# A change to a kernel

A Trainium2 kernel in raw Bass. Each change is traced through the code before it is run; then its result is given, and at the end why.

## The inputs

From the reference program:

~~~python
kernel_name = 'mk_conv_preact_d4_conv_nhwc192_r2_9f517b'
~~~

The reference program's inputs, by name, type and shape:

~~~text
x: float32 [4, 32, 32, 96]
L0_conv_in_proj_weight: float32 [384, 96]
L0_conv_out_proj_weight: float32 [96, 192]
L0_conv_x_proj_weight: float32 [4, 44, 192]
L0_conv_dt_projs_weight: float32 [4, 192, 12]
L0_conv_dt_projs_bias: float32 [4, 192]
L0_conv_A_logs: float32 [768, 16]
L0_conv_Ds: float32 [768]
L0_conv_out_norm_weight: float32 [192]
L0_conv_out_norm_bias: float32 [192]
L2_conv_in_proj_w: float32 [384, 96]
L2_conv_in_proj_b: float32 [384]
L2_conv_conv_w: float32 [192, 1, 3, 3]
L2_conv_conv_b: float32 [192]
L2_conv_x_proj_w: float32 [38, 192]
L2_conv_dt_proj_w: float32 [192, 6]
L2_conv_dt_proj_b: float32 [192]
L2_conv_A_log: float32 [192, 16]
L2_conv_Ds: float32 [192]
L2_conv_ln_g: float32 [192]
L2_conv_ln_b: float32 [192]
L2_conv_out_proj_w: float32 [96, 192]
L2_conv_out_proj_b: float32 [96]
L3_conv_in_proj_weight: float32 [384, 96]
L3_conv_out_proj_weight: float32 [96, 192]
L3_conv_x_proj_weight: float32 [4, 44, 192]
L3_conv_dt_projs_weight: float32 [4, 192, 12]
L3_conv_dt_projs_bias: float32 [4, 192]
L3_conv_A_logs: float32 [768, 16]
L3_conv_Ds: float32 [768]
L3_conv_out_norm_weight: float32 [192]
L3_conv_out_norm_bias: float32 [192]
~~~

## The kernel

This version passes the check below. Parts that the changes do not touch are left out, as marked.

~~~python
from contextlib import ExitStack, contextmanager
import concourse.bass as bass
from concourse import mybir
F32 = mybir.dt.float32
BF16 = mybir.dt.bfloat16
ALU = mybir.AluOpType
ACT = mybir.ActivationFunctionType
B, H, W, C = 4, 32, 32, 96
L = H * W
DI = 192
NS = 16
HALF = 512
BLK = 64
NBLK = DI // BLK
NP = NS // 2
RING = 3
# ... lines 17 to 27 left out
def group_norm(nc, name, x_cm, g_cm, group_mean):
    with cleared(nc) as (ctx, sems):
        def sb(n, shape):
            return ctx.enter_context(nc.sbuf_tensor(f"{name}_{n}", shape, F32))
# ... lines 32 to 50 left out
        def _(dve):
            done = [0]
            def chained(ins):
                done[0] += 1
                ins.then_inc(dve_step, 1)
# ... lines 56 to 85 left out
        def _(act):
            act.preload_act_table_set("natural_log_exp_and_others")
            act.wait_ge(dve_step, n_stats + 5)
            nc.scalar.activation(logv[:, :], vare[:, :], ACT.Ln).then_inc(logs, 1)
            act.wait_ge(logs, 1)
            nc.scalar.activation(rstd[:, :], logv[:, :], ACT.Exp, scale=-0.5).then_inc(roots, 1)
class Weights:
    def __init__(self, nc, ctx, name):
# ... lines 94 to 96 left out
        self.loaded = ctx.enter_context(nc.semaphore(f"{name}_loaded"))
    def sb(self, n, shape):
        return self.ctx.enter_context(self.nc.sbuf_tensor(f"{self.name}_{n}", shape, F32))
def motif_layer(nc, x_cm, g_cm, ident, cols, ahead):
    with cleared(nc) as (ctx, sems):
        def sb(n, shape=(128, W, C)):
            return ctx.enter_context(nc.sbuf_tensor(f"motif_{n}", list(shape), F32))
# ... lines 104 to 140 left out
        def _(act):
            for k in range(banks_in):
                a, z = k * per_bank, min((k + 1) * per_bank, W)
                act.wait_ge(turned, k + 1)
                nc.scalar.copy(f[:, a:z, :], ps[:, k % 8, 0:(z - a) * C]).then_inc(f_ready, 1)
            act.wait_ge(dve_step, early_steps)
            for n, (t, rows, chans) in enumerate(maps):
# ... lines 148 to 151 left out
                nc.scalar.activation(r[:, rows, chans], t[:, rows, chans], ACT.Identity,
                                     bias=up[:, :]).then_inc(lifted, 1)
                act.wait_ge(lifted, n + 1)
                nc.scalar.activation(r[:, rows, chans], r[:, rows, chans], ACT.Identity,
                                     bias=down[:, :]).then_inc(rounded, 1)
        @block.sync
        def _(sp):
# ... lines 159 to 162 left out
            for w in ahead:
                sp.wait_ge(w.cleared, len(w.clears))
                for to, src in w.loads:
                    sp.dma_start(to, src).then_inc(w.loaded, 16)
# ... lines 167 to 169 left out
        def _(dve):
            done = [0]
            def chained(ins):
                done[0] += 1
                ins.then_inc(dve_step, 1)
                dve.wait_ge(dve_step, done[0])
            def half_product(n, a, b):
                t, rows, chans = maps[n]
                nc.vector.scalar_tensor_tensor(out=t[:, rows, chans], in0=a, scalar=0.5, in1=b, op0=ALU.mult,
                                               op1=ALU.mult).then_inc(halved, 1)
            def floored(n):
                t, rows, chans = maps[n]
# ... lines 182 to 219 left out
            def edge_sums(edge, view, own, right, diag, cross, base):
                for n, (pe_, po_) in enumerate(((right, own), (own, right), (diag, own), (own, diag), (cross, own))):
                    to = view(edge, n)
# ... lines 223 to 230 left out
            for k, n in enumerate((0, 1, 2, 1, 0, 3, 0, 1, 4)):
                ki, kj = divmod(k, 3)
                rows, chans = (slice(None), 5, slice(ki, ki + 2), slice(kj, kj + C - 2)), (slice(None), 5, slice(None), slice(kj, kj + 2))
# ... lines 234 to 239 left out
            for k in range(banks_out):
                dve.wait_ge(back, k + 1)
                xs = x_v[:, :, k * back_bank:(k + 1) * back_bank].rearrange("p q w -> p w q")
                nc.vector.tensor_tensor(xs, xs, ps[0:C, k % 8, :].rearrange("p (w q) -> p w q", w=back_bank),
                                        ALU.add).then_inc(added, 1)
# ... lines 245 to 248 left out
SIDE = 64
FINISH = {("z", 0): (0, 1), ("z", 1): (2, 3), ("shift", 0): (12, 13), ("cent", 0): (14, 16), ("cent", 1): (18, 20),
          ("var", 0): (23, 25), ("out", 0): (27, 29)}
PREPARE = [{("u", 0): (5, 6), ("u", 1): (8, 9), ("bc", 0): (10, 11), ("dt", 0): (22, 24), ("dt", 1): (30, 31),
            ("dt", 2): (32, 33), ("sum", 0): (34, 35), ("u", 2): (36, 37), ("sum", 1): (39, 40), ("sum", 2): (42, 43)},
           {("u", 0): (4, 5), ("u", 1): (7, 8), ("bc", 0): (10, 11), ("dt", 0): (14, 16), ("dt", 1): (18, 20),
            ("dt", 2): (22, 24), ("u", 2): (26, 27), ("sum", 0): (28, 29), ("sum", 1): (31, 32), ("sum", 2): (36, 37)}]
ACT_SOFTPLUS = [{("exp", 0): 28, ("log", 0): 29, ("one", 0): 30, ("less", 0): 31, ("relu", 0): 33, ("exp", 1): 36,
                 ("log", 1): 37, ("one", 1): 38, ("less", 1): 39, ("exp", 2): 39, ("log", 2): 40, ("relu", 1): 41,
                 ("one", 2): 41, ("less", 2): 42, ("relu", 2): 44},
                {("exp", 0): 21, ("log", 0): 22, ("one", 0): 23, ("less", 0): 24, ("relu", 0): 26, ("exp", 1): 27,
                 ("log", 1): 28, ("one", 1): 29, ("less", 1): 30, ("relu", 1): 32, ("exp", 2): 33, ("log", 2): 34,
                 ("one", 2): 35, ("less", 2): 36, ("relu", 2): 38}]
POOL_GAP = [{29: 0, 36: 1, 39: 2}, {22: 0, 28: 1, 34: 2}]
# ... lines 263 to 276 stand in the diff
        self.at = {(r, f): {(key, i): n for n, (_, key, i) in enumerate(side_uses(r, f))}
                   for r, f in ((0, False), (0, True), (1, False))}
        first, later, second = (len(self.at[k]) for k in ((0, False), (0, True), (1, False)))
        self.second, self.image = second, later + second
        self.first_image = len(HEAD_SIDES)
        self.later_images = self.first_image + first + second - self.image
    def base(self, b, r, first):
        if first:
            return self.first_image + (len(self.at[0, False]) if r else 0)
# ... lines 286 to 308 left out
def cross_scan_layer(nc, name, x_cm, g_cm, ident, given, eps):
    DIRS, NT = 2, TURN_TILES
    NJ = DIRS * NBLK // 2
    bank = SideBank()
    with cleared(nc) as (ctx, sems):
        def sb(n, shape, dt=F32):
            return ctx.enter_context(nc.sbuf_tensor(f"{name}_{n}", shape, dt))
# ... lines 316 to 327 left out
        eps_col = sb("eps_col", [128, 1])
# ... lines 329 to 333 left out
        dbl = sb("dbl", [128, 2, L])
        sq_a, sq_b, gate_a, gate_b, y_a, y_b, more = (
            sb(n, [128, L]) for n in ("sq_a", "sq_b", "gate_a", "gate_b", "y_a", "y_b", "more"))
        e_of, l_of = (y_a, sq_a, gate_a), (y_b, sq_b, gate_b)
        delta = sb("delta", [128, NJ, L])
        du_01 = sb("du_01", [128, NJ - 1, L])
        du = [du_01[:, 0, :], du_01[:, 1, :], u[:, NJ - 1, :]]
# ... lines 341 to 348 left out
        y_ps = ctx.enter_context(nc.psum_tensor(f"{name}_y_ps", [128, 3, HALF], F32))
        row_ps = ctx.enter_context(nc.psum_tensor(f"{name}_row_ps", [128, L], F32))
        work_ps = ctx.enter_context(nc.psum_tensor(f"{name}_work_ps", [128, L], F32))
        side_ps = ctx.enter_context(nc.psum_tensor(f"{name}_side_ps", [128, HALF], F32))
# ... lines 353 to 366 left out
        class Turn:
            def __init__(self, b, r, first):
# ... lines 369 to 375 left out
                self.next_order = 1 - r
                self.done_image = b - 1 if self.finish else None
            def use(self, key, i):
                return self.table[key, i] + self.base
        class Head:
            next, next_image, next_order, done_image, finish = 0, 0, 0, None, False
            sides = HEAD_SIDES
            def use(self, key, i):
                return [(k, h) for _, k, h in HEAD_SIDES].index((key, i))
        class Tail:
            done_image, finish = B - 1, True
            sides = TAIL_SIDES
            base = bank.base(B, 0, False)
            def use(self, key, i):
                return self.base + [(k, h) for _, k, h in TAIL_SIDES].index((key, i))
        def over_turns(eng, turn):
            for r in range(2):
                turn(Turn(0, r, True))
            with eng.Fori(1, B) as b:
                for r in range(2):
# ... lines 396 to 401 stand in the diff
        @block.sync
        def _(sp):
            def copy_block(n, q):
                j, half = q // 2, q % 2
                rows = slice(half * BLK, half * BLK + BLK)
                if isinstance(n, int) and n == 0:
                    sp.wait_ge(sp_du, j + 1)
                else:
                    sp.wait_ge(delta_ready, n * NJ + j + 1)
                for side in range(2):
                    to = slice(side * BLK, side * BLK + BLK)
                    sp.dma_start(delta2[to, q, :], delta[rows, j, :]).then_inc(delta2_in[q], 16)
                    sp.dma_start(du2[to, q, :], du[j][rows, :]).then_inc(du2_in[q], 16)
            def store_bc(turn):
                wait_side(sp, turn.use(("bc", 0), 1))
                for d in range(DIRS):
                    sp.dma_start(bc_dram[turn.next_order, d, :, :],
                                 dbl[SIDE * d:SIDE * d + 2 * NS, turn.next_order, :]).then_inc(bc_stored, 16)
            def load_b(G, order, g):
# ... lines 421 to 423 left out
                for h in range(2):
                    row = p + NP * h
                    sp.dma_start(b_rows[h * BLK:(h + 1) * BLK, g % 2, :],
                                 bc_dram[order, d, row:row + 1, :].to_broadcast([BLK, L])).then_inc(b_in[g % 2], 16)
            def load_c(number, G, order, g):
# ... lines 429 to 432 left out
                for h in range(2):
                    row = NS + p + NP * h
                    sp.dma_start(c_rows[h * BLK:(h + 1) * BLK, g % 2, :],
                                 bc_dram[order, d, row:row + 1, :].to_broadcast([BLK, L])).then_inc(c_in[g % 2], 16)
# ... lines 437 to 468 left out
        def _(pe):
# ... lines 470 to 478 left out
            def side(turn, key, i):
                kind, j = key
                n, s = turn.use(key, i), slice(i * HALF, (i + 1) * HALF)
                rows = 128
                if kind == "u":
                    parts = [(w_u[:, j * 128:(j + 1) * 128], g_half(turn.next_image, turn.next_order, i))]
                elif kind == "bc":
                    wait_side(pe, turn.use(("u", 1), 1))
                    k = turn.next_order * 2
                    parts = [(w_bc_a[:, k:k + 2, :], u[:, 0, s]), (w_bc_b[:, k:k + 2, :], u[0:BLK, 1, s])]
                elif kind == "dt":
                    wait_side(pe, turn.use(("bc", 0), 1))
                    parts = [(w_dt[:, turn.next_order, j * 128:(j + 1) * 128], dbl[:, turn.next_order, s])]
                elif kind == "sum":
                    pe.wait_ge(sp_relu, turn.next * NJ + j + 1)
                    parts = [(ident, e_of[j][:, s]), (minus_w[:, :], l_of[j][:, s]), (ident, delta[:, j, s])]
                elif kind == "z":
                    parts = [(w_z[:, j * 128:(j + 1) * 128], g_half(turn.done_image, 0, i))]
                elif kind == "shift":
                    pe.wait_ge(silued, 2 * turn.done_image + 2)
                    rows, parts = C, [(w_ob_a[:, :], gate_a[:, s]), (w_ob_b[:, :], gate_b[0:BLK, s])]
                elif kind == "cent":
                    pe.wait_ge(y_out, 6 * turn.done_image + 6)
                    if j == 0:
                        parts = [(cent_w[:, :], y_a[:, s]), (less_w[0:BLK, :], y_b[0:BLK, s])]
                    else:
                        rows, parts = BLK, [(less_w[:, 0:BLK], y_a[:, s]), (cent_w[0:BLK, 0:BLK], y_b[0:BLK, s])]
                elif kind == "var":
                    wait_side(pe, turn.use(("cent", 1), 1))
# ... lines 508 to 516 stand in the diff
                    nc.tensor.matmul(bank, ident[0:C, :], g_cm[:, 0:HALF], start=True, stop=True)
            def y_half(t, o, i):
                src = read[:, t % READS, :] if isinstance(t, int) else t
                if o == 0:
                    return src[:, i * HALF:(i + 1) * HALF]
                return src.rearrange("p (w h) -> p h w", h=H)[:, i * (H // 2):(i + 1) * (H // 2), :]
            def turn_of(turn):
                o, number = turn.r, turn.number
                for t, (d, p, c) in enumerate(tiles):
                    for at, key, i in turn.sides:
                        if at == t:
# ... lines 528 to 532 left out
                    for i in range(2):
                        m = nc.tensor.matmul(y_ps[i * BLK:(i + 1) * BLK, c, :], fold[:, :], y_half(t, o, i),
                                             start=first, stop=last, skip_group_check=True)
                    m.then_inc(y_added, 1)
                    if t in SKIP_AT:
                        k = SKIP_AT.index(t)
                        rows, j = ((0, 0), (BLK, 0), (0, 1))[k]
                        for i in range(2):
                            nc.tensor.matmul(y_ps[i * BLK:(i + 1) * BLK, k, :],
                                             skip_diag[rows:rows + BLK, o, j, rows:rows + BLK],
                                             y_half(u[rows:rows + BLK, j, :], o, i), start=False, stop=False,
                                             skip_group_check=True)
            for _, key, i in HEAD_SIDES:
                side(Head(), key, i)
                keep_busy(y_ps[:, 2, :], FILL_AFTER.get((key, i), FILL))
            over_turns(pe, turn_of)
# ... lines 549 to 555 stand in the diff
            act.wait_ge(weights, 16 * len(loads))
            nc.scalar.activation(a_neg[:, :, :, :], a_neg[:, :, :, :], ACT.Exp).then_inc(consts, 1)
            act.wait_ge(consts, 1)
            nc.scalar.mul(a_neg[:, :, :, :], a_neg[:, :, :, :], -1.0).then_inc(consts, 1)
            act.wait_ge(consts, 2)
            act.wait_ge(set_up, n_setup)
# ... lines 562 to 567 stand in the diff
                        if j == 0:
                            act.wait_ge(sp_du, turn.next * NJ * 2 - NJ)
# ... lines 570 to 604 stand in the diff
                e, l = e_of[j], l_of[j]
                if kind == "exp":
                    act.wait_ge(sp_abs, 2 * n + 2)
                    nc.scalar.activation(e[:, :], e[:, :], ACT.Exp, scale=-1.0).then_inc(sp_exp, 1)
                elif kind == "log":
                    act.wait_ge(sp_exp, n + 1)
                    if j == 1 and turn.finish:
                        act.wait_ge(x_added, turn.done_image + 2)
                    nc.scalar.activation(l[:, :], e[:, :], ACT.Ln, bias=1.0).then_inc(sp_log, 1)
                elif kind == "one":
                    act.wait_ge(sp_exp, n + 1)
                    if j > 0 or not isinstance(turn, Head):
                        act.wait_ge(sp_gap, n)
                    nc.scalar.activation(more[:, :], e[:, :], ACT.Identity, bias=1.0).then_inc(sp_one, 1)
                elif kind == "less":
                    act.wait_ge(sp_one, n + 1)
                    nc.scalar.activation(more[:, :], more[:, :], ACT.Identity, bias=minus_col[:, :]).then_inc(sp_less, 1)
                else:
                    act.wait_ge(sp_gap, n + 1)
                    nc.scalar.activation(l[:, :], l[:, :], ACT.Relu).then_inc(sp_relu, 1)
            def silu(turn):
                wait_side(act, turn.use(("z", 1), 1))
                nc.scalar.activation(gate_a[:, :], gate_a[:, :], ACT.Silu).then_inc(silued, 1)
                nc.scalar.activation(gate_b[0:BLK, :], gate_b[0:BLK, :], ACT.Silu).then_inc(silued, 1)
                act.preload_act_table_set("natural_log_exp_and_others")
            def root(turn):
                wait_side(act, turn.use(("var", 0), 1))
                nc.scalar.activation(sq_a[:, :], sq_a[:, :], ACT.Exp, scale=-0.5).then_inc(rooted, 1)
            def take_y(image):
                act.wait_ge(y_added, (image + 1) * 2 * NT + SUM0)
                for i, s in halves():
                    for c, to in enumerate((y_a[0:BLK, s], y_a[BLK:128, s], y_b[0:BLK, s])):
                        nc.scalar.copy(to, y_ps[i * BLK:(i + 1) * BLK, c, :]).then_inc(y_out, 1)
                act.wait_ge(y_out, 6 * (image + 1))
                act.sem_inc(y_free, 1)
            def copy_b(number, G, g):
                act.wait_ge(b_in[g % 2], (number * (GROUPS // 2) + g // 2 + 1) * 32)
                act.wait_ge(scanned, (G - 1) * NBLK + 2 + SCAN0)
                nc.scalar.copy(row_ps[:, :], b_rows[:, g % 2, :]).then_inc(b_ready, 1)
            def turn_of(turn):
                o, number = turn.r, turn.number
                for t, (d, p, c) in enumerate(tiles):
# ... lines 647 to 654 left out
                    to = work_ps if c == 2 else decay[:, c, :]
# ... lines 656 to 687 left out
        def _(pool):
# ... lines 689 to 694 left out
            def add_x(turn):
                wait_side(pool, turn.use(("out", 0), 1))
                xs = x_cm[:, bass.ts(turn.done_image, L)]
                nc.gpsimd.tensor_tensor(xs, xs, sq_b[0:C, :], ALU.add).then_inc(x_added, 1)
# ... lines 699 to 722 left out
            def form_du(j):
                wait_side(pool, Head().use(("sum", j), 1))
                nc.gpsimd.tensor_tensor(du[j], delta[:, j, :], u[:, j, :], ALU.mult).then_inc(sp_du, 1)
# ... lines 726 to 734 left out
        def _(dve):
# ... lines 736 to 740 left out
            def setup(ins):
                n[0] += 1
                ins.then_inc(set_up, 1)
            setup(nc.vector.memset(mean_w[:, :], 1.0 / DI))
            setup(nc.vector.memset(less_w[:, :], -1.0 / DI))
            setup(nc.vector.memset(eps_col[:, :], eps))
            setup(nc.vector.memset(minus_col[:, :], -1.0))
            setup(nc.vector.tensor_tensor(fold[:, :], ident[:, 0:BLK], ident[:, BLK:128], ALU.add))
            dve.wait_ge(weights, 16 * len(loads))
            for o in range(2):
                setup(nc.vector.tensor_tensor(skip_sum[:, o, :], skip_w[:, o, 0, :], skip_w[:, o, 1, :], ALU.add))
# ... lines 752 to 761 left out
            setup(nc.vector.tensor_tensor(cent_w[:, :], ident, less_w[:, :], ALU.add))
            assert n[0] == n_setup, n[0]
            def finish_side(turn, key, i):
                kind, j = key
                use, s = turn.use(key, i), slice(i * HALF, (i + 1) * HALF)
                done = turn.done_image
# ... lines 768 to 786 stand in the diff
                if p == 0:
                    dve.wait_ge(du2_in[d * NBLK + c], (number + 1) * PER_BLOCK)
                if c == 0:
                    dve.wait_ge(b_ready, number * GROUPS + g + 1 + READY0)
                to = row_ps if c == 1 else work_ps
                if c == 0:
                    dve.wait_ge(scanned, T + SCAN0)
                nc.vector.tensor_tensor(to[:, :], du2[:, d * NBLK + c, :], row_ps[:, :], ALU.mult).then_inc(injected, 1)
                dve.wait_ge(injected, (number * GROUPS + g) * 2 + c + 1 + INJECT0)
                return to
            def turn_of(turn):
                number = turn.number
                for t, (d, p, c) in enumerate(tiles):
                    T, g = number * NT + t, t // NBLK
                    for at, key, i in turn.sides:
                        if at == t - DVE_LAG and key[0] in ("sum", "cent", "shift", "out"):
# ... lines 803 to 805 left out
                    else:
                        by, fed = work_ps, state[:, c, :]
# ... lines 808 to 811 left out
                    nc.vector.tensor_tensor_scan(state[:, c, way], by[:, way], fed[:, way], 0.0, ALU.mult,
                                                 ALU.add).then_inc(scanned, 1)
# ... lines 814 to 828 left out
class Stage:
# ... lines 830 to 834 left out
        self.sides = sorted((t, key, i) for table in tables for key, ts in table.items() for i, t in enumerate(ts))
        self.index = {(key, i): before + n for n, (_, key, i) in enumerate(self.sides)}
        self.end = before + len(self.sides)
    def use(self, key, i):
        return self.index[key, i]
def conv_weights(nc, ctx, name, hbm, rank):
# ... lines 841 to 854 left out
    w.conv_b = [w.sb(f"conv_b{j}", [128, 2]) for j in range(2)]
    w.out_bias = w.sb("out_bias", [C, 1])
# ... lines 857 to 866 left out
    for i in range(2):
        to = slice(i * BLK, (i + 1) * BLK)
# ... lines 869 to 876 left out
def conv_scan_layer(nc, name, x_cm, g_cm, ident, given, eps):
    NT, NJ, SLOTS = CONV_TILES, 2, NBLK + 1
# ... lines 879 to 882 left out
    head, turns, tail = stages[0], stages[1:-1], stages[-1]
    with cleared(nc) as (ctx, sems):
        def sb(n, shape, dt=F32):
            return ctx.enter_context(nc.sbuf_tensor(f"{name}_{n}", shape, dt))
# ... lines 887 to 898 left out
        eps_col = sb("eps_col", [128, 1])
# ... lines 900 to 903 left out
        conv_b, out_bias, loads, weights = given.conv_b, given.out_bias, given.loads, given.loaded
# ... lines 905 to 907 left out
        dbl = sb("dbl", [SIDE, L])
        def pair(n):
            return sb(f"{n}_a", [128, L]), sb(f"{n}_b", [128, HALF])
        u, delta, du, e_of, l_of, gate, y = (pair(n) for n in ("u", "delta", "du", "e", "l", "gate", "y"))
        more = sb("more", [128, L])
        more_of = (more[:, :], more[:, 0:HALF])
        sq_a = sb("sq_a", [128, L])
        sq_b = sb("sq_b", [128, L])
# ... lines 916 to 923 left out
        y_ps = ctx.enter_context(nc.psum_tensor(f"{name}_y_ps", [128, 3, HALF], F32))
        b_ps = [ctx.enter_context(nc.psum_tensor(f"{name}_b_ps{i}", [128, L], F32)) for i in range(2)]
        side_ps = ctx.enter_context(nc.psum_tensor(f"{name}_side_ps", [128, HALF], F32))
        (set_up, consts, side_ready, side_free, conved_s, u_ready, sp_abs, sp_exp, sp_log, sp_one,
         sp_less, sp_gap, sp_relu, sp_du, decay_ready, scanned, injected, b_ready,
         multiplied, y_added, bc_stored, b_in, y_free, y_out, rooted, silued, gated, x_added) = (
            sem(s) for s in (
                "set_up", "consts", "side_ready", "side_free", "conved", "u_ready", "sp_abs",
                "sp_exp", "sp_log", "sp_one", "sp_less", "sp_gap", "sp_relu", "sp_du", "decay_ready",
                "scanned", "injected", "b_ready", "multiplied", "y_added", "bc_stored", "b_in", "y_free", "y_out", "rooted",
                "silued", "gated", "x_added"))
        delta2_in = [sem(f"delta2_in{q}") for q in range(NBLK)]
        du2_in = [sem(f"du2_in{q}") for q in range(NBLK)]
        c_in = [sem(f"c_in{d}") for d in range(2)]
        per_block = (16 * 2, 16 * 2, 16 * 4)
# ... lines 939 to 944 stand in the diff
            return (image * NBLK + q) % SLOTS
        block = ctx.enter_context(nc.Block())
        tiles = [(p, c) for p in range(NP) for c in range(NBLK)]
        n_setup = 4 + 1 + 2 + 2 + 2 + 2 + 9 + 2
        @block.sync
        def _(sp):
            def copy_rows(dst, src, image, q, done):
                for side in range(2):
                    if q < 2:
                        sp.dma_start(dst[quarter(side), slot(image, q), :], src[0][quarter(q), :]).then_inc(done, 16)
                    else:
                        for i, s in halves():
                            sp.dma_start(dst[quarter(side), slot(image, q), s], src[1][quarter(i), :]).then_inc(done, 16)
            def copy_block(image, q):
                sp.wait_ge(sp_du, image * NJ + q // 2 + 1)
# ... lines 960 to 962 left out
                copy_rows(delta2, delta, image, q, delta2_in[q])
                if was >= 0:
                    sp.wait_ge(injected, was * NT + NT - NBLK + last + 1 + INJECT0)
                copy_rows(du2, du, image, q, du2_in[q])
            def store_bc(stage):
                wait_side(sp, stage.use(("bc", 0), 0))
                sp.dma_start(bc_dram[stage.next, :, :], dbl[0:2 * NS, :]).then_inc(bc_stored, 16)
            def load_b(image, g):
                G = image * NP + g
# ... lines 972 to 976 left out
            def load_c(image, g):
                G = image * NP + g
# ... lines 979 to 1007 left out
        def _(pe):
# ... lines 1009 to 1014 left out
            def side(stage, key, i):
                kind, j = key
                n, s = stage.use(key, i), slice(i * HALF, (i + 1) * HALF)
                folded, parts = False, []
                rows = 128
                if kind == "u":
                    rows = (128, BLK)[j]
                    parts = [(w_u[:, j * 128:j * 128 + rows], g_half(stage.next, s))]
                elif kind == "conv":
                    wait_side(pe, stage.use(("u", 1), 1))
                    folded = True
                    parts = [[(conv_diag[:, k, :], padded_b[:, k // 3 + h * H // 2:k // 3 + (h + 1) * H // 2,
                                                           k % 3:k % 3 + W]) for h in range(2)] for k in range(9)]
                elif kind == "bc":
                    pe.wait_ge(u_ready, (stage.next + 1) * 2)
                    folded = True
                    parts = [[(w_bc_a[:, :], u[0][:, t]) for _, t in halves()],
                             [(w_bc_b[quarter(h), :], u[1][quarter(h), :]) for h in range(2)]]
                elif kind == "dt":
                    wait_side(pe, stage.use(("bc", 0), 0))
                    if j == 0:
                        parts = [(w_dt[:, 0:128], dbl[:, s])]
                    else:
                        folded = True
                        parts = [[(w_dt[:, 128:128 + BLK], dbl[:, t]) for _, t in halves()]]
                elif kind == "sum":
                    pe.wait_ge(sp_relu, stage.next * NJ + j + 1)
                    parts = [(ident, e_of[j][:, s]), (minus_w[:, :], l_of[j][:, s]), (ident, delta[j][:, s])]
                elif kind == "z":
                    if j == 0:
                        parts = [(w_z[:, 0:128], g_half(stage.done, s))]
                    else:
                        folded = True
                        parts = [[(w_z[:, 128:128 + BLK], g_half(stage.done, t)) for _, t in halves()]]
                elif kind == "shift":
                    pe.wait_ge(silued, 2 * stage.done + 2)
                    rows, parts = C, [(w_ob_a[:, :], gate[0][:, s]), (w_ob_b[quarter(i), :], gate[1][quarter(i), :])]
                elif kind == "cent":
                    pe.wait_ge(y_out, 5 * stage.done + 5)
                    if j == 0:
                        parts = [(cent_w[:, :], y[0][:, s]), (less_w[quarter(i), :], y[1][quarter(i), :])]
                    else:
                        folded = True
                        parts = [[(less_w[:, 0:BLK], y[0][:, t]) for _, t in halves()],
                                 [(cent_w[quarter(h), quarter(h)], y[1][quarter(h), :]) for h in range(2)]]
                elif kind == "var":
                    wait_side(pe, stage.use(("cent", 1), 0))
# ... lines 1062 to 1075 stand in the diff
                    nc.tensor.matmul(bank, ident[0:C, :], g_cm[:, 0:HALF], start=True, stop=True)
            for _, key, i in head.sides:
                side(head, key, i)
                keep_busy(y_ps[:, 2, :], FILL_AFTER.get((key, i), FILL))
            for turn in turns:
                number = turn.number
                for t, (p, c) in enumerate(tiles):
                    for at, key, i in turn.sides:
                        if at == t:
# ... lines 1085 to 1088 left out
                    for i, s in halves():
                        m = nc.tensor.matmul(y_ps[quarter(i), c, :], fold[:, :], read[:, t % READS, s],
                                             start=t < NBLK, stop=t >= NT - NBLK, skip_group_check=True)
                    m.then_inc(y_added, 1)
                    if t in SKIP_AT:
                        k = SKIP_AT.index(t)
                        for i, s in halves():
                            if k < 2:
                                lhs, rhs = skip_diag[quarter(k), 0, quarter(k)], u[0][quarter(k), s]
                            else:
                                lhs, rhs = skip_diag[quarter(i), 1, quarter(i)], u[1][quarter(i), :]
                            nc.tensor.matmul(y_ps[quarter(i), k, :], lhs, rhs, start=False, stop=False,
                                             skip_group_check=True)
# ... lines 1102 to 1108 stand in the diff
            act.wait_ge(weights, 16 * len(loads))
            nc.scalar.activation(a_neg[:, :, :], a_neg[:, :, :], ACT.Exp).then_inc(consts, 1)
            act.wait_ge(consts, 1)
            nc.scalar.mul(a_neg[:, :, :], a_neg[:, :, :], -1.0).then_inc(consts, 1)
            act.wait_ge(consts, 2)
            act.wait_ge(set_up, n_setup)
# ... lines 1115 to 1152 stand in the diff
                e, l, m = e_of[j], l_of[j], more_of[j]
                if kind == "exp":
                    act.wait_ge(sp_abs, 3 * stage.next + 2 + j)
                    nc.scalar.activation(e[:, :], e[:, :], ACT.Exp, scale=-1.0).then_inc(sp_exp, 1)
                elif kind == "log":
                    act.wait_ge(sp_exp, n + 1)
                    nc.scalar.activation(l[:, :], e[:, :], ACT.Ln, bias=1.0).then_inc(sp_log, 1)
                elif kind == "one":
# ... lines 1161 to 1163 left out
                    nc.scalar.activation(m, e[:, :], ACT.Identity, bias=1.0).then_inc(sp_one, 1)
                elif kind == "less":
                    act.wait_ge(sp_one, n + 1)
                    nc.scalar.activation(m, m, ACT.Identity, bias=minus_col[:, :]).then_inc(sp_less, 1)
                else:
                    act.wait_ge(sp_gap, n + 1)
                    nc.scalar.activation(l[:, :], l[:, :], ACT.Relu).then_inc(sp_relu, 1)
            def silu(stage):
                if stage.done is not None:
                    wait_side(act, stage.use(("z", 1), 0))
                    for g in gate:
                        nc.scalar.activation(g[:, :], g[:, :], ACT.Silu).then_inc(silued, 1)
                if stage.next is not None:
# ... lines 1177 to 1183 stand in the diff
                    act.sem_inc(side_free, 1)
                act.preload_act_table_set("natural_log_exp_and_others")
            def root(stage):
                wait_side(act, stage.use(("var", 0), 1))
                nc.scalar.activation(sq_a[:, :], sq_a[:, :], ACT.Exp, scale=-0.5).then_inc(rooted, 1)
            def take_y(image):
                act.wait_ge(y_added, (image + 1) * NT + SUM0)
                for i, s in halves():
                    for c in range(2):
                        nc.scalar.copy(y[0][quarter(c), s], y_ps[quarter(i), c, :]).then_inc(y_out, 1)
                nc.scalar.copy(y[1][:, :], y_ps[:, 2, :]).then_inc(y_out, 1)
                act.wait_ge(y_out, 5 * (image + 1))
                act.sem_inc(y_free, 1)
            def copy_b(G):
# ... lines 1198 to 1200 left out
                nc.scalar.copy(b_ps[G % 2][:, :], b_rows[:, :]).then_inc(b_ready, 1)
            def after(stage, key, i):
                if key == ("u", 1) and i == 1 and stage is head:
# ... lines 1204 to 1246 left out
        def _(pool):
            def softplus(stage, kind, j):
# ... lines 1249 to 1254 left out
                else:
                    wait_side(pool, stage.use(("sum", j), 1 - j))
                    for q in ((0, 1), (2,))[j]:
                        pool.wait_ge(du2_in[q], stage.next * per_block[q])
                    nc.gpsimd.tensor_tensor(du[j][:, :], delta[j][:, :], u[j][:, :], ALU.mult).then_inc(sp_du, 1)
            def add_x(stage):
                wait_side(pool, stage.use(("out", 0), 1))
                xs = x_cm[:, bass.ts(stage.done, L)]
                nc.gpsimd.tensor_tensor(xs, xs, sq_b[0:C, :], ALU.add).then_inc(x_added, 1)
# ... lines 1264 to 1280 left out
        def _(dve):
# ... lines 1282 to 1286 left out
            def setup(ins):
                n[0] += 1
                ins.then_inc(set_up, 1)
# ... lines 1290 to 1308 left out
            setup(nc.vector.tensor_tensor(cent_w[:, :], ident, less_w[:, :], ALU.add))
            assert n[0] == n_setup, n[0]
            dve.wait_ge(set_up, n_setup)
            def tap(image, k):
                acc = conved[:, :].rearrange("p (h w) -> p h w", w=W)
                src, wk = padded_a[:, k // 3:k // 3 + H, k % 3:k % 3 + W], conv_w[:, 0, k:k + 1]
                if k == 0:
                    dve.wait_ge(u_ready, image * 2)
                    ins = nc.vector.tensor_scalar(acc, src, wk, None, ALU.mult)
                else:
                    dve.wait_ge(conved_s, image * 9 + k)
                    ins = nc.vector.scalar_tensor_tensor(out=acc, in0=src, scalar=wk, in1=acc, op0=ALU.mult, op1=ALU.add)
                ins.then_inc(conved_s, 1)
# ... lines 1322 to 1337 stand in the diff
                row = b_ps[G % 2]
                if p == 0:
                    dve.wait_ge(du2_in[c], (number + 1) * per_block[c])
                if c == 0:
                    dve.wait_ge(b_ready, G + 2)
                to = row if c == 2 else b_ps[1 - G % 2]
                if c < 2:
                    dve.wait_ge(scanned, T + SCAN0)
                nc.vector.tensor_tensor(to[:, :], du2[:, slot(number, c), :], row[:, :], ALU.mult).then_inc(injected, 1)
                return to
            wait_side(dve, head.use(("u", 0), 1))
            for k in range(9):
                tap(0, k)
            for turn in turns:
                number = turn.number
                for t, (p, c) in enumerate(tiles):
                    T = number * NT + t
                    if turn.next is not None:
                        if t in CONV_TAPS and 0 in CONV_TAPS[t]:
                            wait_side(dve, turn.use(("u", 0), 1))
                        for k in CONV_TAPS.get(t, ()):
# ... lines 1359 to 1366 left out
                    nc.vector.tensor_tensor_scan(state[:, t % STATES, :], decay[:, t % DECAYS, :], fed[:, :], 0.0,
                                                 ALU.mult, ALU.add).then_inc(scanned, 1)
# ... lines 1369 to 1371 left out
def network(nc, hbm, out):
    with ExitStack() as ctx:
        def sb(n, shape):
            return ctx.enter_context(nc.sbuf_tensor(n, shape, F32))
# ... lines 1376 to 1381 left out
        loaded = ctx.enter_context(nc.semaphore("loaded"))
# ... lines 1383 to 1385 left out
        with ExitStack() as held:
            w0 = cross_weights(nc, held, "L0", arrays("L0"), 12)
            with nc.Block() as block:
                @block.sync
                def _(sp):
# ... lines 1391 to 1396 left out
                    for to, src in w0.loads:
                        sp.dma_start(to, src).then_inc(w0.loaded, 16)
# ... lines 1399 to 1420 left out
def _ssm_arrays(np, n, in_w, out_w, xp, dtw, dtb, a_logs, ds, norm_w, norm_b, orders, dirs):
# ... lines 1422 to 1431 left out
    bc = np.stack([np.tile(xp[k, rank:].T, (1, 4)) for k in flat], 1)
# ... lines 1433 to 1440 left out
    bias = np.zeros((orders, 128 * nj), np.float32)
# ... lines 1442 to 1454 left out
def kernel(**inputs):
# ... lines 1456 to 1462 left out
    rows = np.arange(128)
    part = np.arange(128) // 32
# ... lines 1465 to 1468 left out
        a, _ = _ssm_arrays(np, n, g("in_proj_weight"), g("out_proj_weight"), g("x_proj_weight"),
                           g("dt_projs_weight"), g("dt_projs_bias"), g("A_logs"), g("Ds"), g("out_norm_weight"),
                           g("out_norm_bias"), 2, 2)
# ... lines 1472 to 1489 left out
~~~

## The check

Each version is built for the chip and then run in the instruction-level simulator with its race detector on. The run must end, and the outputs must be finite and agree with the reference within bounds. A version can fail by a data race, a semaphore race, a deadlock, NaN or inf, wrong values, a read of memory that it has not written, or a refusal by the build. The simulator fills memory that was never written with NaN and refuses most reads of bytes that still belong to an earlier tile.

## Change 1, to the kernel above

~~~diff
--- before.py
+++ after.py
@@ -263,14 +263,15 @@
 ACT_SIDES = ("u", "bc", "dt", "sum", "z", "cent", "var")
 SILU_AT, RSTD_AT, Y_AT, ADD_AT = 10, 29, 3, 33
 SKIP_AT = (1, 2, 3)
-FILL, FILL_FIRST = 1, 2
-FILL_AFTER = {(("z", 1), 1): 4, (("var", 0), 1): 0, (("out", 0), 0): 0, (("out", 0), 1): 0, (("sum", 2), 1): 0,
-              (("sum", 1), 0): 0}
+FILL, FILL_FIRST = 0, 2
+FILL_AFTER = {(("z", 1), 1): 4, (("u", 1), 1): 1, (("bc", 0), 1): 2, (("dt", 2), 1): 2, (("sum", 0), 1): 1,
+              (("cent", 1), 1): 1}
 COPY_BELOW, COPY_ABOVE = (1, 2, 3), ((13, 13, 14), (11, 11, 12))
 def side_uses(r, finish):
     table = {**(FINISH if finish else {}), **PREPARE[r]}
     return sorted((t, key, i) for key, ts in table.items() for i, t in enumerate(ts))
 HEAD_SIDES = side_uses(1, False)
+RING = 4
 TAIL_SIDES = [s for s in side_uses(0, True) if s[1] in FINISH]
 class SideBank:
     def __init__(self):
@@ -396,6 +397,13 @@
                     turn(Turn(b, r, False))
         def wait_side(eng, n):
             eng.wait_ge(side_free, n + 2)
+        ring = (side_ps[:, :], row_ps[:, 0:HALF], row_ps[:, HALF:L], work_ps[:, 0:HALF])
+        assert len(ring) == RING
+        def place(turn, key, i):
+            if isinstance(turn, (Head, Tail)):
+                order = [(k, h) for _, k, h in turn.sides]
+                return order.index((key, i)), ring[order.index((key, i)) % RING]
+            return None, side_ps[:, :]
         block = ctx.enter_context(nc.Block())
         tiles = [(d, p, c) for d in range(DIRS) for p in range(NP) for c in range(NBLK)]
         n_setup = 4 + 1 + 2 + 4 + 4 + 2
@@ -508,9 +516,13 @@
                     parts = [(mean_w[:, :], sq_a[:, s]), (mean_w[0:BLK, :], sq_b[0:BLK, s])]
                 else:
                     rows, parts = C, [(w_o_a[:, :], gate_a[:, s]), (w_o_b[:, :], gate_b[0:BLK, s])]
-                pe.wait_ge(side_free, n + 1)
+                at, to = place(turn, key, i)
+                if not at:
+                    pe.wait_ge(side_free, n + 1)
+                elif at >= RING:
+                    pe.wait_ge(side_free, n + 2 - RING)
                 for k, (lhs, rhs) in enumerate(parts):
-                    m = nc.tensor.matmul(side_ps[0:rows, :], lhs, rhs, start=(k == 0), stop=(k == len(parts) - 1))
+                    m = nc.tensor.matmul(to[0:rows, :], lhs, rhs, start=(k == 0), stop=(k == len(parts) - 1))
                 m.then_inc(side_ready, 1)
             def keep_busy(bank, n):
                 for _ in range(n):
@@ -549,7 +561,7 @@
             pe.wait_ge(scanned, B * 2 * NT + SCAN0)
             for _, key, i in TAIL_SIDES:
                 side(Tail(), key, i)
-                keep_busy(row_ps[:, 0:HALF], FILL_AFTER.get((key, i), FILL))
+                keep_busy(y_ps[:, 2, :], FILL_AFTER.get((key, i), FILL))
         @block.scalar
         def _(act):
             act.preload_act_table_set("natural_log_exp_and_others")
@@ -562,6 +574,7 @@
             def take(turn, key, i):
                 kind, j = key
                 n, s = turn.use(key, i), slice(i * HALF, (i + 1) * HALF)
+                held = place(turn, key, i)[1]
                 act.wait_ge(side_ready, n + 1)
                 if kind == "u":
                     if not isinstance(turn, Head):
@@ -570,35 +583,35 @@
                         if j == 2:
                             for q in range(2 * j, 2 * j + 2):
                                 act.wait_ge(du2_in[q], turn.next * PER_BLOCK)
-                    ins = nc.scalar.copy(u[:, j, s], side_ps[:, :])
+                    ins = nc.scalar.copy(u[:, j, s], held[:, :])
                 elif kind == "bc":
-                    ins = nc.scalar.copy(dbl[:, turn.next_order, s], side_ps[:, :])
+                    ins = nc.scalar.copy(dbl[:, turn.next_order, s], held[:, :])
                 elif kind == "dt":
                     if not isinstance(turn, Head) and i == 0:
                         for q in range(2 * j, 2 * j + 2):
                             act.wait_ge(delta2_in[q], turn.next * PER_BLOCK)
                     bias = dt_bias[:, turn.next_order, j:j + 1]
-                    nc.scalar.activation(e_of[j][:, s], side_ps[:, :], ACT.Abs, bias=bias).then_inc(sp_abs, 1)
-                    ins = nc.scalar.activation(delta[:, j, s], side_ps[:, :], ACT.Relu, bias=bias)
+                    nc.scalar.activation(e_of[j][:, s], held[:, :], ACT.Abs, bias=bias).then_inc(sp_abs, 1)
+                    ins = nc.scalar.activation(delta[:, j, s], held[:, :], ACT.Relu, bias=bias)
                 elif kind == "sum":
                     if not isinstance(turn, Head):
                         act.wait_ge(sp_du, 2 * (turn.next * NJ + j) + i + 1 - NJ)
-                    ins = nc.scalar.copy(delta[:, j, s], side_ps[:, :])
+                    ins = nc.scalar.copy(delta[:, j, s], held[:, :])
                     if i == 1:
                         ins.then_inc(delta_ready, 1)
                         act.wait_ge(delta_ready, turn.next * NJ + j + 1)
                         act.sem_inc(side_free, 1)
                         return
                 elif kind == "z":
-                    ins = nc.scalar.copy(gate_a[:, s] if j == 0 else gate_b[0:BLK, s], side_ps[0:(128, BLK)[j], :])
+                    ins = nc.scalar.copy(gate_a[:, s] if j == 0 else gate_b[0:BLK, s], held[0:(128, BLK)[j], :])
                 elif kind == "cent":
                     if j == 1 and i == 0:
                         act.wait_ge(x_added, turn.done_image + 1)
                     act.wait_ge(gated, 4 * turn.done_image + 2 * j + i + 1)
                     to, r = ((sq_a, 128), (sq_b, BLK))[j]
-                    ins = nc.scalar.activation(to[0:r, s], side_ps[0:r, :], ACT.Square)
+                    ins = nc.scalar.activation(to[0:r, s], held[0:r, :], ACT.Square)
                 else:
-                    ins = nc.scalar.activation(sq_a[:, s], side_ps[:, :], ACT.Ln, bias=eps_col[:, :])
+                    ins = nc.scalar.activation(sq_a[:, s], held[:, :], ACT.Ln, bias=eps_col[:, :])
                 ins.then_inc(side_free, 1)
             def softplus(turn, kind, j):
                 n = turn.next * NJ + j
@@ -768,19 +781,20 @@
                 if kind == "sum" and i == 0:
                     for q in range(2 * j, 2 * j + 2):
                         dve.wait_ge(du2_in[q], turn.next * PER_BLOCK)
+                held = place(turn, key, i)[1]
                 dve.wait_ge(side_ready, use + 1)
                 if kind == "sum":
-                    nc.vector.tensor_tensor(du[j][:, s], side_ps[:, :], u[:, j, s], ALU.mult).then_inc(sp_du, 1)
+                    nc.vector.tensor_tensor(du[j][:, s], held[:, :], u[:, j, s], ALU.mult).then_inc(sp_du, 1)
                     return
                 if kind == "cent":
                     gate, r = ((gate_a, 128), (gate_b, BLK))[j]
-                    nc.vector.tensor_tensor(gate[0:r, s], gate[0:r, s], side_ps[0:r, :], ALU.mult).then_inc(gated, 1)
+                    nc.vector.tensor_tensor(gate[0:r, s], gate[0:r, s], held[0:r, :], ALU.mult).then_inc(gated, 1)
                 elif kind == "shift":
                     xs = x_cm[:, bass.ts(done, L)][:, s]
-                    nc.vector.tensor_tensor(xs, xs, side_ps[0:C, :], ALU.add).then_inc(side_free, 1)
+                    nc.vector.tensor_tensor(xs, xs, held[0:C, :], ALU.add).then_inc(side_free, 1)
                 else:
                     dve.wait_ge(rooted, done + 1)
-                    nc.vector.tensor_tensor(sq_b[0:C, s], sq_a[0:C, s], side_ps[0:C, :], ALU.mult).then_inc(side_free, 1)
+                    nc.vector.tensor_tensor(sq_b[0:C, s], sq_a[0:C, s], held[0:C, :], ALU.mult).then_inc(side_free, 1)
             def inject_tile(number, t):
                 T, (d, p, c) = number * NT + t, tiles[t]
                 g = t // NBLK
@@ -939,6 +953,12 @@
         MULT0, SCAN0, SUM0, INJECT0 = NBLK + 1, DECAYS, READS, 1
         def wait_side(eng, n):
             eng.wait_ge(side_free, n + 2)
+        ring = (side_ps[:, :], b_ps[0][:, 0:HALF], b_ps[0][:, HALF:L], b_ps[1][:, 0:HALF])
+        def place(stage, key, i):
+            if stage is head or stage is tail:
+                at = stage.use(key, i) - stage.use(*stage.sides[0][1:])
+                return at, ring[at % RING]
+            return None, side_ps[:, :]
         def quarter(i):
             return slice(i * BLK, (i + 1) * BLK)
         def slot(image, q):
@@ -1062,14 +1082,18 @@
                     parts = [(mean_w[:, :], sq_a[:, s]), (mean_w[quarter(i), :], sq_b[quarter(i), 0:HALF])]
                 else:
                     rows, parts = C, [(w_o_a[:, :], gate[0][:, s]), (w_o_b[quarter(i), :], gate[1][quarter(i), :])]
-                pe.wait_ge(side_free, n + 1)
+                at, to = place(stage, key, i)
+                if not at:
+                    pe.wait_ge(side_free, n + 1)
+                elif at >= RING:
+                    pe.wait_ge(side_free, n + 2 - RING)
                 for k, part in enumerate(parts):
                     flags = {"start": k == 0, "stop": k == len(parts) - 1}
                     if folded:
                         for h, (lhs, rhs) in enumerate(part):
-                            m = nc.tensor.matmul(side_ps[quarter(h), :], lhs, rhs, skip_group_check=True, **flags)
+                            m = nc.tensor.matmul(to[quarter(h), :], lhs, rhs, skip_group_check=True, **flags)
                     else:
-                        m = nc.tensor.matmul(side_ps[0:rows, :], part[0], part[1], **flags)
+                        m = nc.tensor.matmul(to[0:rows, :], part[0], part[1], **flags)
                 m.then_inc(side_ready, 1)
             def keep_busy(bank, n):
                 for _ in range(n):
@@ -1102,7 +1126,7 @@
             pe.wait_ge(scanned, B * NT + SCAN0)
             for _, key, i in tail.sides:
                 side(tail, key, i)
-                keep_busy(b_ps[0][:, 0:HALF], FILL_AFTER.get((key, i), FILL))
+                keep_busy(y_ps[:, 2, :], FILL_AFTER.get((key, i), FILL))
         @block.scalar
         def _(act):
             act.preload_act_table_set("natural_log_exp_and_others")
@@ -1115,38 +1139,39 @@
             def take(stage, key, i):
                 kind, j = key
                 n, s = stage.use(key, i), slice(i * HALF, (i + 1) * HALF)
+                held = place(stage, key, i)[1]
                 act.wait_ge(side_ready, n + 1)
                 if kind == "u":
                     to, r = ((padded_a, 128), (padded_b, BLK))[j]
                     if j == 0:
                         act.wait_ge(conved_s, stage.next * 9)
                     ins = nc.scalar.activation(to[0:r, 1 + i * H // 2:1 + (i + 1) * H // 2, 1:W + 1],
-                                               side_ps[0:r, :].rearrange("p (h w) -> p h w", w=W), ACT.Identity,
+                                               held[0:r, :].rearrange("p (h w) -> p h w", w=W), ACT.Identity,
                                                bias=in_bias[j][0:r, 0, j:j + 1])
                 elif kind == "bc":
                     act.wait_ge(bc_stored, stage.next * 16)
-                    nc.scalar.copy(dbl[:, 0:HALF], side_ps[0:BLK, :])
-                    ins = nc.scalar.copy(dbl[:, HALF:L], side_ps[BLK:128, :])
+                    nc.scalar.copy(dbl[:, 0:HALF], held[0:BLK, :])
+                    ins = nc.scalar.copy(dbl[:, HALF:L], held[BLK:128, :])
                 elif kind == "dt":
                     if i == 0:
                         for q in ((0, 1), (2,))[j]:
                             act.wait_ge(delta2_in[q], stage.next * per_block[q])
                     bias = dt_bias[j][:, j:j + 1]
-                    nc.scalar.activation(e_of[j][:, s], side_ps[:, :], ACT.Abs, bias=bias).then_inc(sp_abs, 1)
-                    ins = nc.scalar.activation(delta[j][:, s], side_ps[:, :], ACT.Relu, bias=bias)
+                    nc.scalar.activation(e_of[j][:, s], held[:, :], ACT.Abs, bias=bias).then_inc(sp_abs, 1)
+                    ins = nc.scalar.activation(delta[j][:, s], held[:, :], ACT.Relu, bias=bias)
                 elif kind == "sum":
-                    ins = nc.scalar.copy(delta[j][:, s], side_ps[:, :])
+                    ins = nc.scalar.copy(delta[j][:, s], held[:, :])
                 elif kind == "z":
-                    ins = nc.scalar.activation(gate[j][:, s], side_ps[:, :], ACT.Identity,
+                    ins = nc.scalar.activation(gate[j][:, s], held[:, :], ACT.Identity,
                                                bias=in_bias[j][:, 1, j:j + 1])
                 elif kind == "cent":
                     if j == 1:
                         act.wait_ge(x_added, stage.done + 1)
                     act.wait_ge(gated, 3 * stage.done + 2 * j + i + 1)
                     to = (sq_a, sq_b)[j]
-                    ins = nc.scalar.activation(to[:, s], side_ps[:, :], ACT.Square)
+                    ins = nc.scalar.activation(to[:, s], held[:, :], ACT.Square)
                 else:
-                    ins = nc.scalar.activation(sq_a[:, s], side_ps[:, :], ACT.Ln, bias=eps_col[:, :])
+                    ins = nc.scalar.activation(sq_a[:, s], held[:, :], ACT.Ln, bias=eps_col[:, :])
                 ins.then_inc(side_free, 1)
             def softplus(stage, kind, j):
                 n = stage.next * NJ + j
@@ -1177,7 +1202,8 @@
                     n = stage.use(("conv", 1), 0)
                     act.wait_ge(side_ready, n + 1)
                     act.wait_ge(sp_du, stage.next * NJ)
-                    nc.scalar.activation(u[1][:, :], side_ps[:, :], ACT.Silu, bias=conv_b[1][:, 1:2]).then_inc(u_ready, 1)
+                    held = place(stage, ("conv", 1), 0)[1]
+                    nc.scalar.activation(u[1][:, :], held[:, :], ACT.Silu, bias=conv_b[1][:, 1:2]).then_inc(u_ready, 1)
                     act.wait_ge(conved_s, (stage.next + 1) * 9)
                     nc.scalar.activation(u[0][:, :], conved[:, :], ACT.Silu, bias=conv_b[0][:, 0:1]).then_inc(u_ready, 1)
                     act.wait_ge(u_ready, stage.next * 2 + 2)
@@ -1322,16 +1348,17 @@
             def finish_side(stage, key, i):
                 kind, j = key
                 use, s = stage.use(key, i), slice(i * HALF, (i + 1) * HALF)
+                held = place(stage, key, i)[1]
                 dve.wait_ge(side_ready, use + 1)
                 if kind == "cent":
-                    nc.vector.tensor_tensor(gate[j][:, s], gate[j][:, s], side_ps[:, :], ALU.mult).then_inc(gated, 1)
+                    nc.vector.tensor_tensor(gate[j][:, s], gate[j][:, s], held[:, :], ALU.mult).then_inc(gated, 1)
                 elif kind == "shift":
                     xs = x_cm[:, bass.ts(stage.done, L)][:, s]
-                    nc.vector.scalar_tensor_tensor(out=xs, in0=side_ps[0:C, :], scalar=out_bias[:, 0:1], in1=xs,
+                    nc.vector.scalar_tensor_tensor(out=xs, in0=held[0:C, :], scalar=out_bias[:, 0:1], in1=xs,
                                                    op0=ALU.add, op1=ALU.add).then_inc(side_free, 1)
                 else:
                     dve.wait_ge(rooted, stage.done + 1)
-                    nc.vector.tensor_tensor(sq_b[0:C, s], sq_a[0:C, s], side_ps[0:C, :], ALU.mult).then_inc(side_free, 1)
+                    nc.vector.tensor_tensor(sq_b[0:C, s], sq_a[0:C, s], held[0:C, :], ALU.mult).then_inc(side_free, 1)
             def inject_tile(number, t):
                 T, (p, c) = number * NT + t, tiles[t]
                 G = number * NP + p
~~~

### Trace

1. The hunks in order:
- Constants: `FILL` becomes 0, `FILL_AFTER` gets new entries, and `RING = 4` rebinds the module name set to 3 above.
- Cross layer `ring`/`place`: sides of Head and Tail rotate over `side_ps`, both banks of `row_ps` and the first bank of `work_ps`. Turns keep `side_ps`.
- Cross PE `side`: the wait on `side_free` is dropped for places 1 to 3 and becomes `n + 2 - RING` from place 4. The matmul target is `to`.
- Cross tail: the filler target moves from `row_ps[:, 0:HALF]` to `y_ps[:, 2, :]`.
- Cross `take` and `finish_side`: they read `held`.
- Conv layer: the same set, with the ring over `side_ps`, `b_ps[0]` (two banks) and `b_ps[1]` (first bank). The tail filler moves from `b_ps[0]` to `y_ps[:, 2, :]`.
- Conv `silu`: reads `held` for ("conv", 1).

2. Shapes and banks. Each ring entry is [128, 512] F32, which is 2048 bytes, one bank. `row_ps` is [128, 1024], so its slices at 0 and 512 each fill a bank, and `work_ps[:, 0:HALF]` is one bank too. Matmul targets `to[0:rows, :]`, or `to[quarter(h), :]` in conv, stay inside a bank. ScalarE and VectorE may read PSUM, and each VectorE instruction here has a single PSUM input. The operands are legal, and PSUM does not grow.

3. `place` indices. Cross: `turn.sides` holds (t, key, i), and `order.index((key, i))` gives 0, 1, 2 and so on. Conv: `stage.use(*stage.sides[0][1:])` passes (key, i) of the first side, so `at` starts at 0. Producer and consumer call the same function, hence writer and reader agree on the bank. `if not at` covers both None and 0, so the first Head/Tail side still waits for every earlier release.

4. Does the relaxed wait let a slot be overwritten early? Releases start from an offset of 1: `wait_side(n)` waits for n + 2, meaning side n is released. Place 4 with index n reuses the slot of n - 4, whose release is (n - 4) + 2 = n - 2. The code waits for `n + 2 - 4` = n - 2. Place 5 gives n - 2 likewise for its own n, and so does the last place. The count is exact provided that releases arrive in order.

5. Do they arrive in order in the tail? In cross, z0, z0, z1, z1 are released by ScalarE. Shift matmuls wait for `silued`, and Silu follows `wait_side` on ("z", 1), 1, so all z releases precede them. Shift is released by VectorE, cent by ScalarE after `gated`, which VectorE raises in `finish_side`. The printed tables put shift ahead of cent, and VectorE's queue is strict FIFO, so shift's instructions are issued first. Var follows `wait_side` of cent(1). Out is released by VectorE after `rooted`, and rooted follows var(0,1). No release is seen to overtake another, although the shift-to-cent link rests on VectorE's FIFO order alone.

6. Are the borrowed banks free at the start of the tail? The tail is preceded by `pe.wait_ge(scanned, B * 2 * NT + SCAN0)`. The last scan reads `row_ps` or `work_ps` as `by`/`fed`, and injections precede the scans. When all scans are complete, those banks have no reader among the printed lines. Conv has `pe.wait_ge(scanned, B * NT + SCAN0)` in the same role. In Head, the first `copy_b` writes `row_ps` from ScalarE; its place in ScalarE's order relative to the head takes is left out.

7. Now the filler in the cross tail. `TAIL_SIDES` keeps the FINISH entries: places 0 to 3 are z(0,0) at t=0, z(0,1) at 1, z(1,0) at 2, z(1,1) at 3. `FILL_AFTER` has `(("z", 1), 1): 4`, so right after place 3 the PE issues four times
`nc.tensor.matmul(bank, ident[0:C, :], g_cm[:, 0:HALF], start=True, stop=True)`
with `bank = y_ps[:, 2, :]`. That overwrites all 128 partitions and 512 columns of bank 2. What does that bank hold then?

8. It holds channel block c=2 of the last image's y: `nc.tensor.matmul(y_ps[i * BLK:(i + 1) * BLK, c, :], ...)`. The reader is `take_y(image)`, with image = B - 1 = 3: it waits for `y_added` of (3 + 1) * 2 * NT + SUM0, which is reached only by the final y matmul of the last turn, then performs six copies, the third and sixth reading bank 2. So this read cannot start until the PE has finished its turns, and belongs after them. In the old code the tail filler went to `row_ps`, so y survived until read.

9. Is there any PE wait between the last y matmul and the filler that implies `take_y(3)` is done? In PE order: `over_turns(pe, turn_of)` is followed directly by the wait on `scanned`, which VectorE raises and which says nothing about `y_out`. Place 0 waits for `side_free` n + 1, the release of the previous side, already possible before `take_y`. Kind "z" has no wait in `side`. Places 1, 2 and 3 now have none at all. `keep_busy` has no wait: its `for` line stands directly above the matmul. The first waits that mention later ScalarE work are `silued` for shift and `y_out, 6 * turn.done_image + 6` for cent, both after the four fillers. `y_free` is raised after the six copies, but no printed tail line on PE waits for it.

10. Even if ScalarE runs `take_y(3)` before its z takes, the PE does not need those takes: four z banks are available without release. PE spends four matmuls, then writes bank 2, against six ScalarE copies of 512 elements. If ScalarE instead runs the z takes first, the filler lands earlier than any copy. Either way nothing orders the PE write with the ScalarE read of the same bank and quadrants, and the Trainium skill's PSUM page says this pairing raises a collision; the hardware does not arbitrate.

11. Conv tail: z fillers go to `y_ps[:, 2, :]` after z(1) with i=1 if such a side exists; z(1) is folded with `wait_side(act, stage.use(("z", 1), 0))`, so that entry may not match. Cent(1,1) likewise. There the filler may be absent. The cross layer's finding does not depend on it.

12. The rebound `RING`: any use of the value 3 elsewhere is in lines left out, so it stays open. The head's filler to `y_ps` bank 2 is unchanged in target and precedes the first y matmul on the same queue.

13. Weighing: ring counting and borrowed banks hold in the printed lines. The moved tail filler overwrites y of image 3 with no order against `take_y`, and this holds on every schedule as an unordered pair. Lost y values would follow as wrong output, but the race detector should meet the unordered PSUM access first. The forecast is a data race in the first cross layer's tail.

Verdict before the run: it fails with a data race (chance of passing: 5 in 100).

### Result

The version failed with a data race.

~~~text
PsumBankConflict: PSUM bank conflict (core 0): Activation READ(L0_y_ps) and the earlier PE WRITE(L0_y_ps) both use PSUM bank 2, partitions 0-31, and nothing orders them: the earlier instruction is PE instruction #1214 and engine Activation is only synchronized with PE instructions through #1206.
Prior Instruction I-2478 :  PE Matmult out=[dt.float32@L0_y_ps_set+1024:[[1536, 128], [1, 512]]] in=[dt.float32@g_cm_set:[[4096, 96], [1, 512]], dt.float32@ident_set:[[128, 96], [1, 128]]] start_tensor_calc=True stop_tensor_calc=True tile_size=(128, 128) tile_position=(0, 0) 
Current Instruction I-4396 : ACT TensorCopy out=[dt.float32@L0_y_b_set:[[1024, 64], [1, 512]]] in=[dt.float32@L0_y_ps_set+1024:[[1536, 64], [1, 512]]]  update:S[L0_y_out]++1
~~~

## Trying a fix

Steps 7 to 10 found it: PE #1214 is the fourth filler on `L0_y_ps+1024`, I-4396 the third `take_y` copy, synchronized only through #1206. The filler needs a bank nobody holds: `work_ps[:, HALF:L]`, outside the ring. Conv's twin line gets `b_ps[1][:, HALF:L]`.

~~~diff
--- before.py
+++ after.py
@@ -562,5 +562,5 @@
             for _, key, i in TAIL_SIDES:
                 side(Tail(), key, i)
-                keep_busy(y_ps[:, 2, :], FILL_AFTER.get((key, i), FILL))
+                keep_busy(work_ps[:, HALF:L], FILL_AFTER.get((key, i), FILL))
         @block.scalar
         def _(act):
@@ -1127,5 +1127,5 @@
             for _, key, i in tail.sides:
                 side(tail, key, i)
-                keep_busy(y_ps[:, 2, :], FILL_AFTER.get((key, i), FILL))
+                keep_busy(b_ps[1][:, HALF:L], FILL_AFTER.get((key, i), FILL))
         @block.scalar
         def _(act):
~~~

The `scanned` wait puts every scan, and the decays and injections the scans waited for, ahead of both tail fillers, and no ring entry covers either new bank. No PSUM or semaphore count is added. The remaining risk is a fault hidden behind the stop in L0: the conv head borrows `b_ps` banks while left-out lines may already issue `copy_b`. That risk is real but smaller than the evidence for a pass. Chance of passing: 76 in 100.

The patched version passed the check.

The run confirms that the cross-layer fault is gone and that nothing hidden behind it fails the check, the conv head named in the forecast included; the patched version was not run on a chip. The patch cures the fault without a new wait and gives up nothing of the change but the filler's target bank. The conv hunk was not tested alone, and step 11 leaves open whether a filler is issued there, so it is not proven.

## Why change 1 failed

The deciding rule, from the message and the Trainium skill's PSUM page, is that two engines' accesses to one bank and quadrant must be ordered. Before the change the tail filler went to `row_ps[:, 0:HALF]`, which is idle once `scanned` is met.

A chip could be harmed too, because a filler that lands before the copy destroys y, and one that lands during it raises `PSUM_COLLISION`. No chip run is shown.

The trace in hindsight. The forecast was right, and steps 7 to 9 decided it. Step 10's timing comparison is a guess that the verdict did not need. Step 6 left ScalarE's order in the head open and step 12 left other uses of `RING` open; both rest on left-out lines. The patched version keeps the ring and `RING = 4`, so in the simulator neither brought a failure. Step 11 left the conv tail unsure; the message names only `L0_y_ps`, and the passing run had both filler lines changed, so neither settles it.

To carry over. When filler matmuls are moved to another PSUM bank, or waits on the same queue are relaxed, find the last access of another engine to that bank and the wait that puts the filler after it; a wait on a different consumer, such as `scanned` here, need not cover it.
